# A change to a kernel

A Trainium2 kernel in raw Bass. Each change is traced through the code before it is run; then its result is given, and at the end why.

## The inputs

From the reference program:

~~~python
kernel_name = 'mk_macaron_d1_jaxref_r8_a7ddfe'
_drawn_inputs = setup_inputs
def setup_inputs(seed: int=0):
    np.random.seed(seed)
    _w = jnp.asarray
    def _L0_attn_setup():
        import jax, jax.numpy as jnp
        import numpy as np
        H = 32
        DN = 128
        DR = 64
        DV = 128
        DQ = DN + DR
        HID = 512
        NEG_INF = -1e+30
        key = jax.random.key(seed)
        k0, k1, k2, k3 = jax.random.split(key, 4)
        B, S = (4, 128)
        hidden_states = jax.random.normal(k0, (B, S, HID), dtype=jnp.float32)
        wq = jax.random.normal(k1, (HID, H * DQ), dtype=jnp.float32) * 0.02
        wkv = jax.random.normal(k2, (HID, H * (DN + DV) + DR), dtype=jnp.float32) * 0.02
        wo = jax.random.normal(k3, (H * DV, HID), dtype=jnp.float32) * 0.02
        return {'hidden_states': hidden_states, 'wq': wq, 'wkv': wkv, 'wo': wo}
    _L0_attn_in = _L0_attn_setup()
    def _L0_ffn_setup():
        import jax, jax.numpy as jnp
        import numpy as np
        BATCH, SEQ, D = (2, 256, 512)
        K, TOPK, RANK = (64, 16, 16)
        ALPHA = 32.0
        SCALING = ALPHA / RANK
        key = jax.random.key(seed)
        k1, k2, k3, k4 = jax.random.split(key, 4)
        x = jax.random.normal(k1, (BATCH, SEQ, D), dtype=jnp.float32)
        A = jax.random.normal(k2, (K, RANK, D), dtype=jnp.float32) * 0.02
        B = jax.random.normal(k3, (K, D, RANK), dtype=jnp.float32) * 0.02
        Wr = jax.random.normal(k4, (K, D), dtype=jnp.float32) * 0.02
        return {'x': x, 'A': A, 'B': B, 'Wr': Wr}
    _L0_ffn_in = _L0_ffn_setup()
    _d = {'L0_attn_hidden_states': _L0_attn_in['hidden_states'], 'L0_attn_wq': _L0_attn_in['wq'], 'L0_attn_wkv': _L0_attn_in['wkv'], 'L0_attn_wo': _L0_attn_in['wo'], 'L0_ffn_A': _L0_ffn_in['A'], 'L0_ffn_B': _L0_ffn_in['B'], 'L0_ffn_Wr': _L0_ffn_in['Wr']}
    _x0 = _d['L0_attn_hidden_states']
    _d['L0_attn_hidden_states'] = jax.random.normal(jax.random.fold_in(jax.random.key(seed), 1), (4, 256, 512), dtype=_x0.dtype)
    del _x0
    return _d
def setup_inputs(seed=0):
    import zlib
    import numpy as np
    out = dict(_drawn_inputs(seed))
    spreads = {}
    factors = {'L0_attn_wq': 4.189, 'L0_ffn_A': 2.73, 'L0_ffn_Wr': 2.896}
    for name, (base, spread) in spreads.items():
        noise = np.random.default_rng([zlib.crc32(name.encode()), seed]).standard_normal(out[name].shape)
        drawn = base * np.exp(spread * noise) if base else spread * noise
        out[name] = jnp.asarray(drawn.astype(out[name].dtype))
    for name, factor in factors.items():
        out[name] = (out[name] * factor).astype(out[name].dtype)
    return out
~~~

## The kernel

This version passes the check below. Parts that the changes do not touch are left out, as marked.

~~~python
from contextlib import ExitStack
import concourse.bass as bass
from concourse import mybir
F32 = mybir.dt.float32
F32R = mybir.dt.float32r
ALU = mybir.AluOpType
ACT = mybir.ActivationFunctionType
P = 128
D = 512
KD = D // P
TOKENS = 1024
NT = TOKENS // P
SEQ = 256
HALF = TOKENS // 2
TH = NT // 2
HEADS = 32
DH = 128
PAIRS = HEADS // 2
EXPERTS = 64
RANK = 16
TOPK = 16
KR = EXPERTS * RANK
NR = KR // P
UPW = EXPERTS + KR
# ... lines 25 to 30 stand in the diff
A21 = S3
KIND = {"q": 0, "k": 1}
GROUPS = 4
VOPS = 7
V_WEIGHT = (A11, A12, S2, S3, A22, S1, S4)
# ... lines 36 to 45 left out
def build_macaron(nc, x_in, up_w, down_w, wqk, wv, wo, out):
    ctx = ExitStack()
    with ctx:
        base = 2048
        where = {}
        def place(name, shape, dtype, at=None):
            nonlocal base
            size = 4
            for n in shape[1:]:
                size *= n
            off = base if at is None else at
            if at is None:
                base += -(-size // 32) * 32
            where[name] = off
            return nc.alloc_sbuf_tensor_at(name, shape, dtype, offset=off)
# ... lines 61 to 70 left out
        upT_hi = place("upT_hi", [P, KD, UPW], F32R)
        upT_lo = place("upT_lo", [P, KD, UPW], F32R)
# ... lines 73 to 76 left out
        s1 = place("s1", [P, HALF], F32)
        s2 = place("s2", [P, HALF], F32)
        s7 = {g: place(f"s7{g}", [P, HALF], F32) for g in "qk"}
        xa = place("xa", [P, D], F32)
# ... lines 81 to 100 left out
        at = where["upT_hi"]
# ... lines 102 to 107 left out
        at = where["downT_hi"]
# ... lines 109 to 117 left out
        hT_hi = place("hT_hi", [P, NR, P], F32R, at=where["v"])
        hT_lo = place("hT_lo", [P, NR, P], F32R, at=where["v"] + 4 * NR * P)
        hg = place("hg", [P, KR], F32, at=where["v_raw"])
# ... lines 121 to 126 stand in the diff
        at = where["upT_hi"] + 16 * D + 56 * D
        ring.append(place("ring2", [P, 2, 2, D], F32R, at=at))
        vs2 = place("vs2", [P, TH, D], F32, at=at + 16 * D)
        vs17 = place("vs17", [P, TH, D], F32, at=where["s1"])
# ... lines 131 to 134 left out
        keep_v = nc.dram_tensor("keep_v", [PAIRS, 2, 2, P, 2 * 2 * DH], F32, kind="Internal").ap()
        keep_vraw = nc.dram_tensor("keep_vraw", [PAIRS, 2, 2, P, 2 * DH], F32, kind="Internal").ap()
# ... lines 137 to 139 left out
        upT_raw = place("upT_raw", [P, KD, UPW], F32, at=where["xc_lo"] + 4 * 2 * HALF * B12)
        upT2_hi = place("upT2_hi", [P, KD, UPW], F32R, at=where["xc_hi"])
        upT2_lo = place("upT2_lo", [P, KD, UPW], F32R, at=where["xc_hi"] + 4 * KD * UPW)
        downT2_hi = place("downT2_hi", [P, NR, D], F32R, at=where["xc_hi"] + 8 * KD * UPW)
        downT2_lo = place("downT2_lo", [P, NR, D], F32R, at=where["xc_hi"] + 8 * KD * UPW + 4 * NR * D)
        keep_up = [nc.dram_tensor(f"keep_up{i}", [P, KD * UPW], F32, kind="Internal").ap() for i in range(2)]
        keep_down = [nc.dram_tensor(f"keep_down{i}", [P, NR * D], F32, kind="Internal").ap() for i in range(2)]
# ... lines 147 to 152 stand in the diff
            down0_loaded down1_loaded down2_loaded down3_loaded
            wo_loaded w_loaded out_stored v0_loaded v1_loaded
            warm_zeroed consts_zeroed consts_ready half_ready
            up_hi up_split down_hi down_split
            stats_a stats_b var_a var_b vareps_a vareps_b rstd_a rstd_b xn_ready xa_ready
# ... lines 158 to 170 left out
        up_loaded = [s[f"up{k}_loaded"] for k in range(KD)]
# ... lines 172 to 179 left out
        def mm3(dst, a_hi, a_lo, b_hi, b_lo, first, last, onto=False):
            nc.tensor.matmul(dst, a_hi, b_lo, start=first, stop=False, skip_group_check=onto)
            nc.tensor.matmul(dst, a_lo, b_hi, start=False, stop=False, skip_group_check=onto)
            return nc.tensor.matmul(dst, a_hi, b_hi, start=False, stop=last, skip_group_check=onto)
        def pe_ffn_transpose(pe, n):
            pe.wait_ge(s["xn_ready"], n + 1)
            for k in range(KD):
                last = nc.tensor.transpose(tb[:, k * P:(k + 1) * P], xn[:, k * P:(k + 1) * P], ident[:])
            last.then_inc(s["xT_ready"], 1)
# ... lines 189 to 196 stand in the diff
                        last.then_inc(s["up_ready"], 1)
        def pe_ffn_up(pe, n, used=None, again=False):
            u_hi, u_lo = (upT2_hi, upT2_lo) if again else (upT_hi, upT_lo)
            pe.wait_ge(s["xT_split"], n + 1)
            for c, (a, b) in enumerate(CHUNKS):
                if used is not None and c < 2:
                    pe.wait_ge(s["fill_done"], used - 1 + c)
                for k in range(KD):
# ... lines 205 to 210 stand in the diff
                if i == 0 or c != before:
                    pe.wait_ge(s["hg_ready"], 3 * n + c + 1)
                before = c
                last = nc.tensor.transpose(eb[i // 4][:, (i % 4) * P:(i % 4 + 1) * P],
                                           hg[:, i * P:(i + 1) * P], ident[:])
                if i % 4 == 3:
                    last.then_inc(s["hT_ready"], 1)
        def pe_ffn_down(pe, n, dst=fb, first=False, last_tile=False, again=False):
            d_hi, d_lo = (downT2_hi, downT2_lo) if again else (downT_hi, downT_lo)
            if not first and not last_tile:
                pe.wait_ge(s["combined"], n)
            for i in range(NR):
                if first and i % 2 == 0:
                    pe.wait_ge(s["down_split"], i // 2 + 1)
                if i % 4 == 0:
                    pe.wait_ge(s["hT_split"], 2 * n + 1 + i // 4)
                last = mm3(dst[:, :], hT_hi[:, i, :], hT_lo[:, i, :],
                           d_hi[:, i, :], d_lo[:, i, :], i == 0, i == NR - 1)
            last.then_inc(s["down_ready"], 1)
        def pe_att_transpose(pe, t, first=False, dst=lb):
            pe.wait_ge(s["xa_ready"], t + 1)
            if not first:
                pe.wait_ge(s["xaT_split"], t)
            for k in range(KD):
                last = nc.tensor.transpose(dst[:, k * P:(k + 1) * P], xa[:, k * P:(k + 1) * P], ident[:])
            last.then_inc(s["xaT_ready"], 1)
# ... lines 237 to 283 left out
        def pe_v(pe, g, i, c):
            n = VOPS * g + i
            if c == 0:
                pe.wait_ge(s["v_weight_split"], n + 1)
# ... lines 288 to 297 left out
            elif i == 2:
                pe.wait_ge(s["v_snap1"], TH * g + c + 1)
# ... lines 300 to 304 left out
            elif i == 4:
                pe.wait_ge(s["v_snap7"], TH * g + c + 1)
            elif i == 5:
                pe.wait_ge(s["v_snap2"], TH * g + c + 1)
# ... lines 309 to 317 left out
        def pe_output(pe, p, t):
            if t >= 2 or not isinstance(p, int) or p > 0:
                pe.wait_ge(s["fill_done"], 8 * p + t - 1)
            for h in range(2):
                last = mm3(fp[t % 2][:, :], attT_hi[:, h, t * P:(t + 1) * P],
                           attT_lo[:, h, t * P:(t + 1) * P], wo_hi[:, h, :], wo_lo[:, h, :],
                           h == 0, h == 1)
            last.then_inc(s["fill_ready"], 1)
# ... lines 326 to 337 left out
        def pe_prob_transpose(pe, u):
            for b in range(2):
                pe.wait_ge(s["p_ready"], 4 * u + 2 * b + 2)
                for i in range(3):
                    last = nc.tensor.transpose(sp[b][:, i * P:(i + 1) * P],
                                               prob[:, b, i * P:(i + 1) * P], ident[:])
                last.then_inc(s["pT_ready"], 1)
        def pe_attend(pe, p, j):
# ... lines 346 to 354 left out
            for b in range(2):
# ... lines 356 to 358 left out
                last = nc.tensor.matmul(pv[:, b * SEQ + P:(b + 1) * SEQ], v_raw[:, half, b, cols],
                                        pT_raw[:, b, :], start=False, stop=True)
            last.then_inc(s["av_ready"], 1)
        def out_tiles(p, j):
            return (p, (0, 1)) if j == 3 else (p - 1, (2 * j + 2, 2 * j + 3))
        def pe_pair(pe, p, first=False, final=False):
            for j in range(4):
# ... lines 366 to 381 left out
                if out:
                    if j == 3:
                        pe.wait_ge(s["wo_split"], p + 1)
# ... lines 385 to 391 stand in the diff
                    if j == 0:
                        pe_m6(pe, "q", p + 1)
                        pe_m7(pe, "q", p + 1)
                    elif j == 1:
                        pe_m2(pe, "k", p + 1)
                        pe_m6(pe, "k", p + 1)
                    elif j == 2:
# ... lines 399 to 405 stand in the diff
                    pe_scores(pe, p, j + 1)
                elif not final:
# ... lines 408 to 410 left out
        def act_copy(dst, src):
            return nc.scalar.copy(dst, src)
# ... lines 413 to 419 stand in the diff
            for i in range(2):
                act.wait_ge(s["hT_ready"], 2 * n + i + 1)
                act_copy(hT_hi[:, 4 * i:4 * i + 4, :].rearrange("p k t -> p (k t)"),
# ... lines 423 to 427 left out
        def act_att_transposed(act, t):
            act.wait_ge(s["xaT_ready"], t + 1)
            act_copy(xc_hi[:, B11:B21 + 1, :, bass.ds(t * P, P)].rearrange("p i k t -> p (i k) t"),
                     lb[:, :].rearrange("p (k t) -> p k t", k=KD)).then_inc(s["xaT_hi_done"], 1)
        def act_att_transposed_half1(act, t, src=lb):
            cols = slice((t - TH) * P, (t - TH + 1) * P)
            act.wait_ge(s["xaT_ready"], t + 1)
            act_copy(half1_raw[:, :, :, cols].rearrange("p i k t -> p (i k) t"),
                     src[:, :].rearrange("p (k t) -> p k t", k=KD))
            act_copy(xc_hi[:, B12:B22 + 1, :, cols].rearrange("p i k t -> p (i k) t"),
                     src[:, :].rearrange("p (k t) -> p k t", k=KD)).then_inc(s["xaT_hi_done"], 1)
        def act_combined(act, t):
            cols = slice((t - TH) * P, (t - TH + 1) * P)
            act.wait_ge(s["comb_step"], 6 * (t - TH + 1))
            act_copy(xc_hi[:, T1:N4 + 1, :, cols].rearrange("p i k t -> p (i k) t"),
                     comb_raw[:, :, :, cols].rearrange("p i k t -> p (i k) t")).then_inc(s["comb_hi"], 1)
# ... lines 444 to 457 left out
        def act_rounded(g, i, src):
            act_copy(raw[g][:, i, :].rearrange("p (b t) -> p b t", b=2), first_blocks(src))
            act_copy(unit_tile(hi, g, i), to_split(src, g)).then_inc(s[f"{g}_hi_done"], 1)
        def act_snap1(act, g, p):
# ... lines 462 to 466 left out
            act_copy(s1[:, :], acc[g][:, :]).then_inc(s[f"{g}_snap"], 1)
        def act_snap2(act, g, p):
# ... lines 469 to 473 left out
            act_copy(s2[:, :], acc[g][:, :]).then_inc(s[f"{g}_snap"], 1)
        def act_snap7(act, g, p):
# ... lines 476 to 478 left out
            act_copy(s7[g][:, :], yz[:, :]).then_inc(s[f"{g}_snap"], 1)
# ... lines 480 to 501 left out
        def act_v_weight(act, n):
            g, i = n // VOPS, n % VOPS
            if n >= SLOTS:
                g0, i0 = (n - SLOTS) // VOPS, (n - SLOTS) % VOPS
                act.wait_ge(s[v_ready(i0)], v_count(g0, i0, TH - 1))
            else:
                act.wait_ge(s["down_ready"], NT)
                act.wait_ge(s["kept"], 64)
            act.wait_ge(s["stage_v_loaded"], 16 * (g + 1))
            if V_WEIGHT[i] in (S1, S2, S3, S4):
                act.wait_ge(s["v_weight_sum"], 4 * g + {S1: 1, S2: 2, S3: 3, S4: 4}[V_WEIGHT[i]])
            act_copy(ring[n % SLOTS][:, 0, :, :], stage_v[min(g, 1)][:, V_WEIGHT[i], :, :]).then_inc(s["v_weight_hi"], 1)
        def act_v_snap(act, g, i, c):
            name, dst = {0: ("v_snap1", vs17), 2: ("v_snap2", vs2), 3: ("v_snap7", vs17)}[i]
# ... lines 516 to 523 left out
        def act_v_high(act, g, block, c):
# ... lines 525 to 529 left out
            act_copy(out_high(block, c, 0), v_src(block, c)).then_inc(s["v_hi_done"], 1)
        def act_v_plain(act, g, c):
            act.wait_ge(s["vx_ready"], v_count(g, 6, c))
            wait_stored(act, g, 3, c)
            act_copy(out_plain(3, c), v_src(3, c)).then_inc(s["v_raw12"], 1)
# ... lines 535 to 564 left out
        def act_prob_transposed(act, u):
            for b in range(2):
                act.wait_ge(s["pT_ready"], 2 * u + b + 1)
                act_copy(pT_raw[:, b, :], sp[b][:, 2 * P:3 * P])
                act_copy(pT_hi[:, b, :], sp[b][:, 0:2 * P]).then_inc(s["pT_hi_done"], 1)
        def act_attended(act, p, j):
# ... lines 571 to 575 left out
            act_copy(attT_hi[:, head, half * HALF:(half + 1) * HALF], pv[:, :]).then_inc(s["av_hi_done"], 1)
        def act_pair(act, p, first=False, final=False):
# ... lines 578 to 612 left out
        def dve_stats(dve, n, which, src):
            stats, var = (s["stats_a"], s["var_a"]) if which == 0 else (s["stats_b"], s["var_b"])
            nc.vector.bn_stats(st[which][:, :], src).then_inc(stats, 1)
            wait_alone(dve, stats, n + 1)
            nc.vector.bn_aggr(mv[which][:, :], st[which][:, :]).then_inc(var, 1)
        def dve_normalise(dve, n, which, src):
            dst, root, done = ((xn, s["rstd_a"], s["xn_ready"]) if which == 0
                               else (xa, s["rstd_b"], s["xa_ready"]))
# ... lines 621 to 627 stand in the diff
        def dve_att_transposed(dve, t):
            dve.wait_ge(s["xaT_hi_done"], t + 1)
            lo(xc_lo[:, B11:B21 + 1, :, bass.ds(t * P, P)].rearrange("p i k t -> p (i k) t"),
               lb[:, :].rearrange("p (k t) -> p k t", k=KD),
               xc_hi[:, B11:B21 + 1, :, bass.ds(t * P, P)].rearrange("p i k t -> p (i k) t")).then_inc(s["xaT_split"], 1)
        def dve_att_transposed_half1(dve, t):
            h = t - TH
            cols = slice(h * P, (h + 1) * P)
            b12, b22 = half1_raw[:, 0, :, cols], half1_raw[:, 1, :, cols]
            t1, t2, t3, n4 = (comb_raw[:, i, :, cols] for i in range(4))
            n = 6 * h
            def f32(tile, i):
                return tile[:, i, :, cols].bitcast(F32)
            dve.wait_ge(s["xaT_hi_done"], t + 1)
            nc.vector.tensor_tensor(t1, b12, f32(xc_hi, B11), ALU.subtract).then_inc(s["comb_step"], 1)
            nc.vector.tensor_tensor(t3, b22, b12, ALU.subtract).then_inc(s["comb_step"], 1)
            dve.wait_ge(s["comb_step"], n + 1)
            nc.vector.tensor_tensor(t1, t1, f32(xc_lo, B11), ALU.subtract).then_inc(s["comb_step"], 1)
            dve.wait_ge(s["comb_step"], n + 3)
            nc.vector.tensor_tensor(t2, b22, t1, ALU.subtract).then_inc(s["comb_step"], 1)
            dve.wait_ge(s["comb_step"], n + 4)
            nc.vector.tensor_tensor(n4, f32(xc_hi, B21), t2, ALU.subtract).then_inc(s["comb_step"], 1)
            lo(xc_lo[:, B12:B22 + 1, :, cols].rearrange("p i k t -> p (i k) t"),
               half1_raw[:, :, :, cols].rearrange("p i k t -> p (i k) t"),
               xc_hi[:, B12:B22 + 1, :, cols].rearrange("p i k t -> p (i k) t")).then_inc(s["xaT_split"], 1)
            dve.wait_ge(s["comb_step"], n + 5)
            nc.vector.tensor_tensor(n4, n4, f32(xc_lo, B21), ALU.add).then_inc(s["comb_step"], 1)
        def dve_combined(dve, t):
            cols = slice((t - TH) * P, (t - TH + 1) * P)
            dve.wait_ge(s["comb_hi"], t - TH + 1)
            lo(xc_lo[:, T1:N4 + 1, :, cols].rearrange("p i k t -> p (i k) t"),
               comb_raw[:, :, :, cols].rearrange("p i k t -> p (i k) t"),
               xc_hi[:, T1:N4 + 1, :, cols].rearrange("p i k t -> p (i k) t")).then_inc(s["comb_split"], 1)
        def dve_gated_transposed(dve, n):
            for i in range(2):
# ... lines 663 to 669 stand in the diff
                step[0] = step[0] + 1
                wait_alone(dve, s["route_step"], step[0])
            dve.wait_ge(s["up_ready"], 3 * n + 1)
            chained(nc.vector.tensor_copy(scs[:, :], ub[0][:, 0:EXPERTS]))
# ... lines 674 to 682 left out
            for c, (a, b) in enumerate(CHUNKS):
                a0 = max(a, EXPERTS)
                e0, ne = (a0 - EXPERTS) // RANK, (b - a0) // RANK
                dve.wait_ge(s["up_ready"], 3 * n + c + 1)
                nc.vector.tensor_tensor(
                    hg[:, e0 * RANK:(e0 + ne) * RANK].rearrange("p (e r) -> p e r", r=RANK),
                    ub[c][:, a0 - a:b - a].rearrange("p (e r) -> p e r", r=RANK),
                    gate[:, e0:e0 + ne].unsqueeze(2).to_broadcast([P, ne, RANK]), ALU.mult).then_inc(s["hg_ready"], 1)
        def dve_gate_inverse(dve, n):
            if not isinstance(n, int) or n > 0:
                dve.wait_ge(s["combined"], n)
            nc.vector.reciprocal(ginv[:, :], gsum[:, :]).then_inc(s["ginv_ready"], 1)
        def dve_combine(dve, n, t, src=fb):
            dve.wait_ge(s["down_ready"], n + 1)
            dve.wait_ge(s["ginv_ready"], n + 1)
            nc.vector.scalar_tensor_tensor(x[:, bass.ds(t, 1), :].rearrange("p o d -> p (o d)"), src[:, :], ginv[:, :],
                                           x[:, bass.ds(t, 1), :].rearrange("p o d -> p (o d)"),
                                           ALU.mult, ALU.add).then_inc(s["combined"], 1)
        def xt(t):
            return x[:, bass.ds(t, 1), :].rearrange("p o d -> p (o d)")
        def dve_softmax_max(dve, u):
            for b in range(2):
                wait_alone(dve, s["scores_ready"], 2 * u + b + 1)
                for i, (a, e) in enumerate(((0, P), (P, 3 * P))):
                    c = 2 * b + i
                    nc.vector.tensor_tensor_reduce(
                        out=sp[b][:, a:e], in0=sp[b][:, a:e], in1=mask[:, a:e], scale=-SCALE,
                        scalar=BIG, op0=ALU.add, op1=ALU.min,
                        accum_out=nmax[:, c:c + 1]).then_inc(s["smax_ready"], 1)
# ... lines 712 to 720 left out
        def dve_low(dve, g, p, i, src):
            dve.wait_ge(s[f"{g}_hi_done"], 4 * p + i + 1)
            lo(unit_tile(lo_t, g, i), to_split(src, g), unit_tile(hi, g, i)).then_inc(s[f"{g}_split"], 1)
        def dve_c11_sum(dve, g, p):
            dve.wait_ge(s[f"{g}y_ready"], 3 * p + 1)
            wait_alone(dve, s[f"{g}_snap"], 3 * p + 1)
            nc.vector.tensor_tensor(yz[:, :], yz[:, :], s1[:, :], ALU.add).then_inc(s[f"{g}_sum"], 1)
# ... lines 728 to 743 left out
        def dve_v_sum(dve, g, block, c):
            i = (1, 4, 5)[block]
            dve.wait_ge(s[v_ready(i)], v_count(g, i, c))
            dve.wait_ge(s[("v_snap1", "v_snap2", "v_snap7")[block]], TH * g + c + 1)
            a = v_bank(i, c)[:, :].rearrange("p (h n) -> p h n", h=2)
            b = (vs2 if block == 1 else vs17)[:, c, :].rearrange("p (h n) -> p h n", h=2)
            if c % 2 == 0:
                dst = v_src(block, c)
            else:
                wait_stored(dve, g, block, c)
                dst = out_plain(block, c)
            nc.vector.tensor_tensor(dst, a, b, ALU.add).then_inc(s["v_sum"], 1)
# ... lines 756 to 772 left out
        def dve_output(dve, p, t):
            dve.wait_ge(s["fill_ready"], 8 * p + t + 1)
            nc.vector.tensor_tensor(x[:, t, :], fp[t % 2][:, :], x[:, t, :], ALU.add).then_inc(s["fill_done"], 1)
# ... lines 776 to 785 left out
        def dve_pair(dve, p, first=False, final=False):
            for j in range(4):
# ... lines 788 to 798 left out
                if not final:
# ... lines 800 to 803 left out
                    elif j == 2:
                        dve_c22(dve, "q", p + 1)
                    else:
                        dve_c22(dve, "k", p + 1)
# ... lines 808 to 814 stand in the diff
                    if j == 1:
                        dve_c11(dve, "k", p + 1)
                    elif j == 2:
# ... lines 818 to 833 stand in the diff
            wait_alone(pool, var, n + 1)
            nc.gpsimd.tensor_scalar(ve[which][:, :], mv[which][:, 1:2], EPS, 1.0, ALU.add,
# ... lines 836 to 839 left out
        def pool_split(pool, hi, lo_, raw, hi_done, hi_count, done):
            nc.gpsimd.tensor_copy(hi, raw).then_inc(hi_done, 1)
            pool.wait_ge(hi_done, hi_count)
            nc.gpsimd.tensor_tensor(lo_, raw, hi.bitcast(F32), ALU.subtract).then_inc(done, 1)
# ... lines 844 to 860 left out
        def pool_w_split(pool, g, p, part):
# ... lines 862 to 866 left out
            if not isinstance(p, int) or p > 0:
                wait_alone(pool, s[f"{g}x_ready"], 4 * p - 1 + part)
# ... lines 869 to 872 left out
        V_SUMS = ((S1, A21, A22, ALU.add, 0), (S2, S1, A11, ALU.subtract, 1),
                  (S3, A11, A21, ALU.subtract, 0), (S4, A12, S2, ALU.subtract, 2))
        def pool_v_sum(pool, g, n, slices=1):
            t = stage_v[min(g, 1)]
            dst, a, b, op, after = V_SUMS[n]
# ... lines 878 to 880 left out
            step = 2 // slices
            for k in range(0, 2, step):
# ... lines 883 to 894 stand in the diff
                pool.wait_ge(s["stage_v_loaded"], 16)
            else:
                pool.wait_ge(s["up_ready"], 3 * NT)
                pool.wait_ge(s["kept"], 64)
            nc.gpsimd.tensor_copy(r[:, 0, :, :], t[:, V_WEIGHT[n], :, :]).then_inc(s["v_weight_hi"], 1)
            pool.wait_ge(s["v_weight_hi"], n + 1)
            for k in range(2):
                last = nc.gpsimd.tensor_tensor(r[:, 1, k, :], t[:, V_WEIGHT[n], k, :],
                                               r[:, 0, k, :].bitcast(F32), ALU.subtract)
            last.then_inc(s["v_weight_split"], 1)
        def pool_w_first(pool, g, n):
# ... lines 906 to 911 left out
            last = nc.gpsimd.tensor_tensor(w_lo[g][:, a:a + 2, :].rearrange("p i n -> p (i n)"),
                                           stage_w[:, a:a + 2, :].rearrange("p i n -> p (i n)"),
                                           w_hi[g][:, a:a + 2, :].rearrange("p i n -> p (i n)").bitcast(F32),
                                           ALU.subtract)
            if n == 2:
                last.then_inc(s[f"w{g}_split"], 1)
        def pool_v_phase(pool):
# ... lines 919 to 927 stand in the diff
                            pool_v_sum(pool, g + 1, 0)
                            pool_v_sum(pool, g + 1, 1)
                        elif j == 6:
# ... lines 931 to 940 left out
        def pool_c22(pool, g, p):
            pool.wait_ge(s[f"{g}_hi_done"], 4 * p + 3)
            nc.gpsimd.tensor_tensor(unit_tile(lo_t, g, 2), to_split(s7[g][:, :], g),
                                    unit_tile(hi, g, 2).bitcast(F32), ALU.subtract).then_inc(s[f"{g}22_split"], 1)
# ... lines 945 to 948 left out
        def pool_pair(pool, p, first=False, last_w=False, final=False):
# ... lines 950 to 975 left out
        def store_v(sp_, g, block):
            row, half = V_BLOCKS[block]
            for c in range(TH):
# ... lines 979 to 984 left out
                for h in range(2):
                    pair = 4 * g + 2 * row + h
                    if c % 2 == 0:
                        dst, src = keep_v[pair, half, c // 2], out_hl[block % 2][:, c // 2, h, :, :].rearrange("p l n -> p (l n)").bitcast(F32)
                    else:
                        dst, src = keep_vraw[pair, half, c // 2], out_raw[block % 2][:, c // 2, h, :]
                    sp_.dma_start(dst, src).then_inc(s[f"stored{block % 2}_{c}"], 16)
# ... lines 992 to 1012 left out
        def _(sync):
            sync.dma_start(x[:, 0, :], x_in[0]).then_inc(s["x0_loaded"], 16)
            for k in range(KD):
                sync.dma_start(upT_raw[:, k, :], up_w[:, k, :]).then_inc(up_loaded[k], 16)
# ... lines 1017 to 1019 left out
                               down_chunk(down_w, c)).then_inc(down_loaded[c], 16)
            sync.dma_start(x[:, 2:NT, :], x_in[2:NT].rearrange("t p d -> p t d")).then_inc(s["xr_loaded"], 16)
# ... lines 1022 to 1028 stand in the diff
            for i, t in enumerate((downT_hi, downT_lo)):
                sync.dma_start(keep_down[i], t[:, :, :].rearrange("p k n -> p (k n)").bitcast(F32)).then_inc(s["kept"], 16)
            sync.wait_ge(s["kept"], 64)
            sync.wait_ge(s["down_ready"], NT)
            load_stage_v(sync, 1)
            for g in range(GROUPS):
                store_v(sync, g, 0)
                if 0 < g < GROUPS - 1:
                    sync.wait_ge(s["v_weight_split"], VOPS * g + 5)
# ... lines 1038 to 1046 left out
            for i in range(2):
                for c in range(TH):
                    sync.wait_ge(s[f"stored{i}_{c}"], 32 * 2 * GROUPS)
# ... lines 1050 to 1056 left out
            sync.wait_ge(s["kx_ready"], 4 * PAIRS)
# ... lines 1058 to 1061 left out
            with sync.Fori(0, NT) as t:
                sync.wait_ge(s["combined"], NT + 1 + t)
# ... lines 1064 to 1066 left out
        def _(pool):
            nc.gpsimd.memset(xa[:, 0:P], 0.0).then_inc(s["warm_zeroed"], 1)
# ... lines 1069 to 1076 left out
            for c in (0, 2 * P):
                nc.gpsimd.affine_select(out=mask[:, c:c + P], in_=mask[:, c:c + P], compare_op=ALU.is_ge,
# ... lines 1079 to 1090 stand in the diff
            pool_v_sum(pool, 0, 0, slices=2)
            pool_rstd(pool, 1, 1)
            pool_rstd(pool, 4, 0)
            pool_v_sum(pool, 0, 1, slices=2)
            pool_v_sum(pool, 0, 2, slices=2)
# ... lines 1096 to 1114 left out
            for c in range(TH):
                pool.wait_ge(s[f"stored0_{c}"], 32 * 2 * GROUPS)
# ... lines 1117 to 1125 left out
        def _(pe):
            pe.wait_ge(s["warm_zeroed"], 1)
            for _ in range(WARM):
                nc.tensor.matmul(lb[:, 0:P], xa[:, 0:P], xa[:, 0:P], start=True, stop=True)
# ... lines 1130 to 1141 stand in the diff
            pe_ffn_down(pe, 1)
            with pe.Fori(3, NT - 1) as t:
                pe_ffn_gated_transpose(pe, t - 1)
                pe_ffn_up(pe, t)
                pe_ffn_transpose(pe, t + 1)
# ... lines 1147 to 1155 left out
            pe_att_transpose(pe, NT - 2)
            pe_ffn_down(pe, NT - 1)
# ... lines 1158 to 1167 stand in the diff
            for g in range(GROUPS):
                for i in range(2 if g == 0 else 0, VOPS):
                    for c in range(TH):
                        if g == 0 and i == 2:
                            pe.wait_ge(s["comb_split"], c + 1)
                        pe_v(pe, g, i, c)
            pe.wait_ge(s["v_low"], low_count(GROUPS - 1, 2, 2))
# ... lines 1175 to 1183 left out
            pe.wait_ge(s["v_low"], 8 * GROUPS)
            pe.wait_ge(s["v_raw12"], 2 * GROUPS)
# ... lines 1186 to 1190 left out
            pe_m3(pe, "k", 0)
            pe_pair(pe, 0, first=True)
# ... lines 1193 to 1201 stand in the diff
            pe_ffn_transpose(pe, NT + 1)
            pe.wait_ge(s["downagain_loaded"], 32)
            with pe.Fori(1, NT - 1) as t:
                pe_ffn_gated_transpose(pe, t + NT - 1)
                pe_ffn_up(pe, t + NT, again=True)
# ... lines 1207 to 1209 left out
            pe_ffn_up(pe, 2 * NT - 1, again=True)
            pe_ffn_down(pe, 2 * NT - 2, again=True)
            pe_ffn_gated_transpose(pe, 2 * NT - 1)
# ... lines 1213 to 1227 stand in the diff
            act_gate_exp(act, 1)
            act_ffn_transposed(act, 2)
# ... lines 1230 to 1250 left out
            act_att_transposed_half1(act, NT - 2)
            act_combined(act, NT - 2)
# ... lines 1253 to 1263 stand in the diff
            act_c11(act, "q", 0)
            act_snap1(act, "k", 0)
# ... lines 1266 to 1292 left out
        @block.vector
        def _(dve):
# ... lines 1295 to 1310 stand in the diff
                    dve_gated_transposed(dve, n - 1)
# ... lines 1312 to 1336 stand in the diff
            with dve.Fori(3, NT - 2) as t:
                step(t, t)
                stats_after(t - 1)
            step(NT - 2, NT - 2, half1=True)
# ... lines 1341 to 1346 left out
            dve_combined(dve, NT - 3)
            dve_att_transposed_half1(dve, NT - 2)
            dve_combine(dve, NT - 1, NT - 1)
            stats_after(NT - 1)
# ... lines 1351 to 1363 stand in the diff
                dve.wait_ge(s[f"stored0_{c}"], 32 * 2 * GROUPS)
            dve_c11(dve, "q", 0)
# ... lines 1366 to 1377 left out
            dve_c12(dve, "k", 0)
            dve_pair(dve, 0, first=True)
# ... lines 1380 to 1387 stand in the diff
            with dve.Fori(1, NT - 1) as t:
                step(t, t + NT, att=False)
            step(NT - 1, 2 * NT - 1, att=False, last=True)
# ... lines 1391 to 1393 left out
def kernel(L0_attn_hidden_states, L0_attn_wq, L0_attn_wkv, L0_attn_wo, L0_ffn_A, L0_ffn_B, L0_ffn_Wr):
# ... lines 1395 to 1401 left out
    down = b.transpose(0, 2, 1).reshape(NR, P, D).transpose(1, 0, 2)
# ... lines 1403 to 1417 left out
~~~

## The check

Each version is built for the chip and then run in the instruction-level simulator with its race detector on. The run must end, and the outputs must be finite and agree with the reference within bounds. A version can fail by a data race, a semaphore race, a deadlock, NaN or inf, wrong values, a read of memory that it has not written, or a refusal by the build. The simulator fills memory that was never written with NaN and refuses most reads of bytes that still belong to an earlier tile.

## Change 1, to the kernel above

~~~diff
--- before.py
+++ after.py
@@ -25,6 +25,7 @@
 WARM = 10
 DC = 4
 CHUNKS = ((0, 384), (384, 768), (768, UPW))
+FIRST = ((0, 384), (384, UPW))
 HEAD = (0, 1, 1, 0)
 B11, B21, B12, B22, T1, T2, T3, N4 = range(8)
 S3, A11, A12, A22, S1, S2, S4 = range(7)
@@ -121,6 +122,8 @@
         xT_hi = place("xT_hi", [P, KD, P], F32R, at=where["s7q"])
         xT_lo = place("xT_lo", [P, KD, P], F32R, at=where["s7k"])
         xn = place("xn", [P, D], F32, at=where["s2"])
+        xT1_hi = place("xT1_hi", [P, KD, P], F32R, at=where["s1"])
+        xT1_lo = place("xT1_lo", [P, KD, P], F32R, at=where["xa"])
         stage_v = [place("stage_v0", [P, 7, 2, D], F32, at=where["wq_hi"]),
                    place("stage_v1", [P, 7, 2, D], F32, at=where["upT_hi"] + 16 * D)]
         ring = [ring0, place("ring1", [P, 2, 2, D], F32R, at=where["upT_hi"])]
@@ -147,6 +150,7 @@
         bank = [ctx.enter_context(nc.psum_tensor(f"bank{i}", [P, 512], F32)) for i in range(8)]
         sp, acc, fp, yz, pv = bank[0:2], {"q": bank[2], "k": bank[3]}, bank[4:6], bank[6], bank[7]
         eb, tb, fb, ub, lb = bank[0:2], bank[2], bank[3], bank[4:7], bank[7]
+        ub2 = [lb, fb, ub[2]]
         vacc = [bank[4], bank[5], bank[0], bank[7]]
         vyz = [bank[2], bank[3], bank[6], bank[1]]
         names = """x0_loaded x1_loaded xr_loaded up0_loaded up1_loaded up2_loaded up3_loaded
@@ -189,8 +193,13 @@
         def pe_ffn_up_first(pe):
             pe.wait_ge(s["xT_split"], 1)
             for k in range(KD):
-                pe.wait_ge(s["up_split"], k + 1)
+                if k == KD - 1:
+                    pe_ffn_transpose(pe, 1)
                 for c, (a, b) in enumerate(CHUNKS):
+                    if c == 0:
+                        pe.wait_ge(s["up_split"], k + 1 if k == 0 else k + 2)
+                    elif k == 0 and c == 1:
+                        pe.wait_ge(s["up_split"], 2)
                     last = mm3(ub[c][:, 0:b - a], xT_hi[:, k, :], xT_lo[:, k, :],
                                upT_hi[:, k, a:b], upT_lo[:, k, a:b], k == 0, k == KD - 1)
                     if k == KD - 1:
@@ -205,6 +214,15 @@
                     last = mm3(ub[c][:, 0:b - a], xT_hi[:, k, :], xT_lo[:, k, :],
                                u_hi[:, k, a:b], u_lo[:, k, a:b], k == 0, k == KD - 1)
                 last.then_inc(s["up_ready"], 1)
+        def pe_ffn_up_second(pe, c):
+            pe.wait_ge(s["xT_split"], 2)
+            a, b = CHUNKS[c]
+            if c == 2:
+                pe.wait_ge(s["hg_ready"], 3)
+            for k in range(KD):
+                last = mm3(ub2[c][:, 0:b - a], xT1_hi[:, k, :], xT1_lo[:, k, :],
+                           upT_hi[:, k, a:b], upT_lo[:, k, a:b], k == 0, k == KD - 1)
+            last.then_inc(s["up_ready"], 1)
         def pe_ffn_gated_transpose(pe, n):
             for i in range(NR):
                 c = next(c for c, (a, b) in enumerate(CHUNKS) if EXPERTS + (i + 1) * P <= b)
@@ -385,7 +403,7 @@
                     if j in (1, 3):
                         pe.wait_ge(s["av_split"], 4 * po + (4 if j == 1 else 2))
                     pe_output(pe, po, ta)
-                    if j < 2:
+                    if j < 2 and not final:
                         pe_output(pe, po, tb_)
                 pe_prob_transpose(pe, u)
                 if not final:
@@ -399,7 +417,7 @@
                         pe_m4(pe, "k", p + 1)
                     else:
                         pe_m3(pe, "k", p + 1)
-                if out and j >= 2:
+                if out and (j >= 2 or final):
                     pe_output(pe, po, tb_)
                 if j < 3:
                     pe.wait_ge(s["pT_split"], 2 * u + 2)
@@ -413,7 +431,7 @@
         def act_down_hi(act, c):
             act.wait_ge(down_loaded[c], 16)
             act_copy(down_chunk(downT_hi, c), down_chunk(downT_raw, c)).then_inc(s["down_hi"], 1)
-        def act_ffn_transposed(act, n):
+        def act_ffn_transposed(act, n, xT_hi=xT_hi):
             act.wait_ge(s["xT_ready"], n + 1)
             act_copy(xT_hi[:, :, :].rearrange("p k t -> p (k t)"), tb[:, :]).then_inc(s["xT_hi_done"], 1)
         def act_gated_transposed(act, n):
@@ -621,7 +639,7 @@
             dve.wait_ge(root, n + 1)
             nc.vector.tensor_scalar(dst[:, :], src, mv[which][:, 0:1], rstd[which][:, :],
                                     ALU.subtract, ALU.mult).then_inc(done, 1)
-        def dve_ffn_transposed(dve, n):
+        def dve_ffn_transposed(dve, n, xT_hi=xT_hi, xT_lo=xT_lo):
             dve.wait_ge(s["xT_hi_done"], n + 1)
             lo(xT_lo[:, :, :].rearrange("p k t -> p (k t)"), tb[:, :],
                xT_hi[:, :, :].rearrange("p k t -> p (k t)")).then_inc(s["xT_split"], 1)
@@ -663,7 +681,7 @@
                 dve.wait_ge(s["hT_hi_done"], 2 * n + i + 1)
                 lo(hT_lo[:, 4 * i:4 * i + 4, :].rearrange("p k t -> p (k t)"), eb[i][:, :],
                    hT_hi[:, 4 * i:4 * i + 4, :].rearrange("p k t -> p (k t)")).then_inc(s["hT_split"], 1)
-        def dve_route(dve, n):
+        def dve_route(dve, n, ub=ub):
             step = [5 * n]
             def chained(ins):
                 ins.then_inc(s["route_step"], 1)
@@ -808,7 +826,7 @@
                         dve_c12(dve, "q", p + 1)
                 if out:
                     dve_output(dve, po, ta)
-                    if j < 2:
+                    if j < 2 and not final:
                         dve_output(dve, po, tb_)
                 dve_prob_transposed(dve, u)
                 if not final:
@@ -818,16 +836,18 @@
                         dve_c21(dve, "k", p + 1)
                     elif j == 3:
                         dve_c12(dve, "k", p + 1)
-                if out and j >= 2:
+                if final and j < 3:
+                    dve_softmax_max(dve, u + 1)
+                if out and (j >= 2 or final):
                     dve_output(dve, po, tb_)
                 if final and j == 3:
                     dve.wait_ge(s["fill_done"], 8 * p + 1)
                     dve_stats(dve, NT, 0, x[:, 0, :])
-                    dve_normalise(dve, NT, 0, x[:, 0, :])
-                else:
+                elif not final:
                     dve_softmax_max(dve, u + 1)
             if final:
                 dve_attended(dve, p, 3)
+                dve_normalise(dve, NT, 0, x[:, 0, :])
         def pool_rstd(pool, n, which):
             var, vareps, done = ((s["var_a"], s["vareps_a"], s["rstd_a"]) if which == 0
                                  else (s["var_b"], s["vareps_b"], s["rstd_b"]))
@@ -883,12 +903,15 @@
                 last = nc.gpsimd.tensor_tensor(t[:, dst, k:k + step, :], t[:, a, k:k + step, :],
                                                t[:, b, k:k + step, :], op)
             last.then_inc(s["v_weight_sum"], 1)
-        def pool_v_weight(pool, n):
+        def pool_v_weight(pool, n, slices=1):
             g, i = n // VOPS, n % VOPS
             pool.wait_ge(s["v_weight_hi"], n + 1)
             r = ring[n % SLOTS]
-            nc.gpsimd.tensor_tensor(r[:, 1, :, :], stage_v[min(g, 1)][:, V_WEIGHT[i], :, :],
-                                    r[:, 0, :, :].bitcast(F32), ALU.subtract).then_inc(s["v_weight_split"], 1)
+            step = 2 // slices
+            for k in range(0, 2, step):
+                last = nc.gpsimd.tensor_tensor(r[:, 1, k:k + step, :], stage_v[min(g, 1)][:, V_WEIGHT[i], k:k + step, :],
+                                               r[:, 0, k:k + step, :].bitcast(F32), ALU.subtract)
+            last.then_inc(s["v_weight_split"], 1)
         def pool_v_first(pool, n):
             r, t = ring[n], stage_v[0]
             if n == 0:
@@ -919,9 +942,13 @@
             for g in range(GROUPS):
                 first_w = {1: "q", 2: "k"}.get(g)
                 for j in range(VOPS):
-                    if VOPS * g + j == 1:
-                        pool.wait_ge(s["comb_split"], TH)
-                    if VOPS * g + j + 2 < VOPS * GROUPS:
+                    if VOPS * g + j == 0:
+                        pool.wait_ge(s["comb_split"], TH - 1)
+                        pool_v_weight(pool, 2, slices=2)
+                    elif VOPS * g + j == 1:
+                        pool.wait_ge(s["comb_step"], 6 * TH)
+                        pool_v_weight(pool, 3)
+                    elif VOPS * g + j + 2 < VOPS * GROUPS:
                         pool_v_weight(pool, VOPS * g + j + 2)
                     if g + 1 < GROUPS:
                         if j == 5:
@@ -1022,7 +1049,7 @@
             load_stage_v(sync, 0)
             load_w(sync, "q", 0)
             load_wo(sync, 0)
-            sync.wait_ge(s["up_split"], KD)
+            sync.wait_ge(s["up_split"], KD + 1)
             for i, t in enumerate((upT_hi, upT_lo)):
                 sync.dma_start(keep_up[i], t[:, :, :].rearrange("p k n -> p (k n)").bitcast(F32)).then_inc(s["kept"], 16)
             sync.wait_ge(s["down_split"], DC)
@@ -1079,12 +1106,13 @@
                                         fill=MASKED, base=0, pattern=[[-1, P]],
                                         channel_multiplier=1).then_inc(s["consts_ready"], 1)
             pool_rstd(pool, 1, 0)
+            pool.wait_ge(s["xn_ready"], 2)
             for c in range(DC):
                 pool.wait_ge(s["down_hi"], c + 1)
                 nc.gpsimd.tensor_tensor(down_chunk(downT_lo, c), down_chunk(downT_raw, c),
                                         down_chunk(downT_hi, c).bitcast(F32),
                                         ALU.subtract).then_inc(s["down_split"], 1)
-            pool.wait_ge(s["up_split"], KD)
+            pool.wait_ge(s["up_split"], KD + 1)
             pool_rstd(pool, 2, 0)
             pool_rstd(pool, 0, 1)
             pool_rstd(pool, 3, 0)
@@ -1130,12 +1158,14 @@
             pe.wait_ge(s["consts_ready"], 1)
             pe_ffn_transpose(pe, 0)
             pe_ffn_up_first(pe)
-            pe_ffn_transpose(pe, 1)
+            pe_ffn_up_second(pe, 0)
+            pe_ffn_up_second(pe, 1)
             pe_ffn_gated_transpose(pe, 0)
-            pe_ffn_up(pe, 1)
+            pe_ffn_up_second(pe, 2)
             pe_ffn_transpose(pe, 2)
-            pe_ffn_down(pe, 0, first=True)
+            pe_ffn_down(pe, 0, dst=ub[0], first=True)
             pe_ffn_gated_transpose(pe, 1)
+            pe.wait_ge(s["combined"], 1)
             pe_ffn_up(pe, 2)
             pe_ffn_transpose(pe, 3)
             pe_att_transpose(pe, 0, first=True)
@@ -1158,10 +1188,10 @@
             pe_v(pe, 0, 0, 2)
             pe.wait_ge(s["xaT_hi_done"], NT - 1)
             pe_v(pe, 0, 0, 3)
+            pe_att_transpose(pe, NT - 1, dst=vyz[3])
             pe_v(pe, 0, 1, 0)
             pe.wait_ge(s["combined"], NT)
             pe_v(pe, 0, 1, 1)
-            pe_att_transpose(pe, NT - 1, dst=vyz[3])
             pe_v(pe, 0, 1, 2)
             pe.wait_ge(s["xaT_hi_done"], NT)
             pe_v(pe, 0, 1, 3)
@@ -1193,9 +1223,11 @@
             with pe.Fori(1, PAIRS - 1) as p:
                 pe_pair(pe, p)
             pe_pair(pe, PAIRS - 1, final=True)
+            for t in (2, 3):
+                pe_output(pe, PAIRS - 1, t)
             pe_ffn_transpose(pe, NT)
             pe.wait_ge(s["av_split"], 4 * PAIRS)
-            for t in range(2, NT):
+            for t in range(4, NT):
                 pe_output(pe, PAIRS - 1, t)
             pe.wait_ge(s["upagain_loaded"], 32)
             pe_ffn_up(pe, NT, used=8 * PAIRS, again=True)
@@ -1213,15 +1245,19 @@
             pe_ffn_down(pe, 2 * NT - 1, dst=lb, last_tile=True, again=True)
         @block.scalar
         def _(act):
-            for k in range(KD):
+            act.wait_ge(up_loaded[0], 16)
+            for part in range(2):
+                a, b = FIRST[part]
+                act_copy(upT_hi[:, 0, a:b], upT_raw[:, 0, a:b]).then_inc(s["up_hi"], 1)
+                if part == 0:
+                    act_ffn_transposed(act, 0)
+            for k in range(1, KD):
                 act.wait_ge(up_loaded[k], 16)
                 act_copy(upT_hi[:, k, :], upT_raw[:, k, :]).then_inc(s["up_hi"], 1)
-                if k == 0:
-                    act_ffn_transposed(act, 0)
             act_down_hi(act, 0)
+            act_ffn_transposed(act, 1, xT1_hi)
             act_down_hi(act, 1)
             act_gate_exp(act, 0)
-            act_ffn_transposed(act, 1)
             act_down_hi(act, 2)
             act_down_hi(act, 3)
             act_gated_transposed(act, 0)
@@ -1253,11 +1289,11 @@
             act_v_weight(act, 2)
             act_v_snap(act, 0, 0, 2)
             act_v_snap(act, 0, 0, 3)
+            act_att_transposed_half1(act, NT - 1, src=vyz[3])
+            act_v_weight(act, 3)
             act_v_high(act, 0, 0, 0)
-            act_att_transposed_half1(act, NT - 1, src=vyz[3])
+            act_combined(act, NT - 1)
             act_v_high(act, 0, 0, 2)
-            act_combined(act, NT - 1)
-            act_v_weight(act, 3)
             for g in range(GROUPS):
                 act_v_group(act, g)
             act_snap1(act, "q", 0)
@@ -1295,16 +1331,23 @@
             dve.wait_ge(s["x0_loaded"], 16)
             dve_stats(dve, 0, 0, x[:, 0, :])
             dve_normalise(dve, 0, 0, x[:, 0, :])
-            for k in range(KD):
-                dve.wait_ge(s["up_hi"], k + 1)
+            for part, (a, b) in enumerate(FIRST):
+                dve.wait_ge(s["up_hi"], part + 1)
+                nc.vector.tensor_tensor(upT_lo[:, 0, a:b], upT_raw[:, 0, a:b], upT_hi[:, 0, a:b].bitcast(F32),
+                                        ALU.subtract).then_inc(s["up_split"], 1)
+                if part == 0:
+                    dve_ffn_transposed(dve, 0)
+            for k in range(1, KD):
+                dve.wait_ge(s["up_hi"], k + 2)
                 nc.vector.tensor_tensor(upT_lo[:, k, :], upT_raw[:, k, :], upT_hi[:, k, :].bitcast(F32),
                                         ALU.subtract).then_inc(s["up_split"], 1)
-                if k == 0:
-                    dve_ffn_transposed(dve, 0)
                 if k == KD - 2:
                     dve.wait_ge(s["x1_loaded"], 16)
                     dve_stats(dve, 1, 0, x[:, 1, :])
-            def step(t, n, att=True, last=False, early=False, stats=True, half1=False, combined=None):
+            dve_normalise(dve, 1, 0, x[:, 1, :])
+            dve_ffn_transposed(dve, 1, xT1_hi, xT1_lo)
+            def step(t, n, att=True, last=False, early=False, stats=True, half1=False, combined=None, opening=False,
+                     src=ub, down=fb):
                 if not last and stats:
                     dve_stats(dve, n + 1, 0, xt(t + 1))
                 if not early:
@@ -1312,25 +1355,25 @@
                     dve_gate_inverse(dve, n - 1)
                 if combined is not None:
                     dve_combined(dve, combined)
-                if not last:
+                if not last and not opening:
                     dve_normalise(dve, n + 1, 0, xt(t + 1))
                 if att:
                     dve_normalise(dve, t - 2, 1, xt(t - 2))
-                dve_route(dve, n)
-                if not last:
+                dve_route(dve, n, src)
+                if not last and not opening:
                     dve_ffn_transposed(dve, n + 1)
                 if half1:
                     dve_att_transposed_half1(dve, t - 2)
                 elif att:
                     dve_att_transposed(dve, t - 2)
                 if not early:
-                    dve_combine(dve, n - 1, t - 1)
+                    dve_combine(dve, n - 1, t - 1, down)
             def stats_after(t):
                 wait_alone(dve, s["combined"], t + 1)
                 dve_stats(dve, t, 1, xt(t))
-            step(0, 0, att=False, early=True, stats=False)
+            step(0, 0, att=False, early=True, stats=False, opening=True)
             dve.wait_ge(s["xr_loaded"], 16)
-            step(1, 1, att=False)
+            step(1, 1, att=False, src=ub2, down=ub[0])
             stats_after(0)
             step(2, 2)
             stats_after(1)
@@ -1351,13 +1394,13 @@
             dve_normalise(dve, NT - 1, 1, x[:, NT - 1, :])
             dve_combined(dve, NT - 2)
             dve_v_sum(dve, 0, 0, 0)
+            dve_att_transposed_half1(dve, NT - 1)
             dve_v_sum(dve, 0, 0, 1)
             dve_v_low(dve, 0, 0, 0)
-            dve_att_transposed_half1(dve, NT - 1)
+            dve_combined(dve, NT - 1)
             dve_v_sum(dve, 0, 0, 2)
             dve_v_sum(dve, 0, 0, 3)
             dve_v_low(dve, 0, 0, 2)
-            dve_combined(dve, NT - 1)
             for g in range(GROUPS):
                 dve_v_group(dve, g)
             for c in range(TH):
@@ -1380,8 +1423,10 @@
             with dve.Fori(1, PAIRS - 1) as p:
                 dve_pair(dve, p)
             dve_pair(dve, PAIRS - 1, final=True)
+            dve_output(dve, PAIRS - 1, 2)
+            dve_output(dve, PAIRS - 1, 3)
             dve_ffn_transposed(dve, NT)
-            for t in range(2, NT):
+            for t in range(4, NT):
                 dve_output(dve, PAIRS - 1, t)
             dve.wait_ge(s["fill_done"], 8 * PAIRS)
             step(0, NT, att=False, early=True)
~~~

### Trace

1. Hunks in order.
   - `FIRST` is added: (0,384), (384,1088).
   - `xT1_hi` goes on s1 and `xT1_lo` on xa. `ub2` is banks 7, 3, 6.
   - `pe_ffn_up_first` takes tile 1's transpose inside it and counts `up_split` to 5. `pe_ffn_up_second` is new.
   - The final pair moves `tb_` outputs, `dve_softmax_max` and `dve_normalise`.
   - `act_ffn_transposed`, `dve_ffn_transposed` and `dve_route` gain parameters.
   - `pool_v_weight` gains slices. Pool's V-phase waits change to `comb_split` 3 and `comb_step` 24.
   - The sync and pool `up_split` waits become KD+1. Pool waits `xn_ready` 2.
   - The PE opening is reordered, and down 0 goes to `ub[0]` (bank 4).
   - Tile 7's attention transpose, its copies and its combinations move earlier on PE, ACT and DVE.
   - The tail outputs 2 and 3 move before the FFN transpose.

2. Sizes. `xT1_hi` is 4·128·4 = 2048 bytes, as are s1 (512·4) and xa (512·4). The overlays add no space. Default arguments such as `xT_hi=xT_hi` bind at the def, and those names already exist there.

3. Do the `up_split` counts agree? DVE increments part 0 → 1, part 1 → 2, k=1 → 3, k=2 → 4, k=3 → 5. PE at k=0 waits 1 for chunk 0 (columns 0–384, exactly FIRST[0]) and 2 for chunk 1; chunk 2 follows. At k=1 it waits 3, at k=3 it waits 5. `up_hi` is 1, 2, then `k + 2` = 3..5. All agree, and sync and pool wait 5.

4. Can the opening deadlock? ACT does part 0, then waits `xT_ready` 1, which PE gives after `xn_ready` 1. DVE's `dve_ffn_transposed(0)` waits `xT_hi_done` 1. PE's transpose 1 at k=3 waits `xn_ready` 2. DVE supplies that after upT_lo k=3 and `rstd_a` 2, from `pool_rstd(pool, 1, 0)`, which stands before pool's new wait. ACT's `act_ffn_transposed(act, 1, xT1_hi)` needs only that transpose and down chunk 0's load. The chain is acyclic.

5. Is xn or tb overwritten too early by tile 1? DVE normalises into xn after its own wait on `xT_hi_done` 1, hence after PE read xn. PE rewrites tb after `xT_split` 1, so both readers are done.

6. Who else holds xa and s1? Warm matmuls read xa before transpose 1 on PE, and `xT1_lo` is written after `xT_hi_done` 2, which follows them. The next xa writer is `dve_normalise(0, 1)` in step 2. It needs `rstd_b` 1, hence stats after `combined` 1, hence `down_ready` 1; PE issues down 0 after `pe_ffn_up_second(pe, 2)`. Matmuls complete in program order by the Trainium skill's TensorE page, so the reads are over. vs17 on s1 is written far later. Overlays in left-out lines cannot be checked.

7. Does early `up_ready` break a hidden order on hg? Formerly `up_ready` 4 followed gated transpose 0; now 4 and 5 precede it, and route 1 writes hg chunk 0 after `up_ready` 4. That would overwrite tile 0's hg. However, step 1 runs `dve_gated_transposed(dve, n - 1)` before the route, waiting `hT_hi_done` 1 and 2. ACT gives the second after `hT_ready` 2, incremented on i = 7. All eight transposes have read hg, so this hazard is covered.

8. Banks in the opening.
   - up_second(0) writes bank 7, last used by the warm matmuls. up_second(1) writes bank 3, otherwise unused so far.
   - up_second(2) writes bank 6 after `hg_ready` 3, so route 0 has finished reading it.
   - Down 0 in bank 4 follows gated transpose 0, which waited `hg_ready` 3. It is read by `dve_combine` with `down=ub[0]`.
   - `pe_ffn_up(pe, 2)` rewrites bank 4 after the new `pe.wait_ge(s["combined"], 1)`, and bank 6 after `hg_ready` 6 in gated transpose 1.
   - `pe_att_transpose(pe, 0, first=True)` writes bank 7 after that same `hg_ready` 6.
   - Down 1 writes bank 3 after `hg_ready` 6 too, and step 2 combines from the default fb.
   - Whether `act_gate_exp` reads scs or a PSUM bank directly is in left-out lines.

9. Counts for tile 1. up_second gives `up_ready` 4, 5, 6 and route 1 waits 3+c+1 = 4, 5, 6. DVE in step 1 does stats 2, gated 0, inverse 0, normalise 2 (xn free since `xT_hi_done` 2), route 1 from ub2, transposed 2, combine 0. PE does second(2), transpose 2 (`xn_ready` 3), down 0 (`hT_split` 1, 2), gated 1. ACT runs gate_exp 1 before transposed 2, while DVE's route 1 comes before its transposed 2. No cycle appears.

10. V phase on PE: tile 7's transpose goes into bank 1 before `pe_v(0,1,0)`. Has bank 1 been released? It was eb[1]; down 7 waited `hT_split` 16, so ACT and DVE are done. `xa_ready` 8 follows `combined` 8 on DVE, and nothing there needs `pe_v(0,1,0)` first, since the normalise precedes `dve_v_sum(0,0,0)`. The later `xaT_hi_done` NT wait before `pe_v(0,1,3)` still protects the bank for ACT's two copies.

11. V phase on ACT and DVE, by hand.
    - ACT: snap 3, half1(7), weight 3, high 0, combined 7, high 2. Weight 3 reuses a ring slot and waits for the earlier user's `v_ready` through `n >= SLOTS`. It needs `v_weight_sum` 3, which pool gave before this phase.
    - DVE: sum 0, half1(7), sum 1, low 0 (needs ACT high 0), combined 7 (needs ACT combined 7, which needs `comb_step` 24 from half1), sum 2, sum 3, low 2.
    - High 0 comes before combined on ACT, and low 0 before combined on DVE. The chain advances. High's exact wait line is left out.

12. Pool's loop. Index 0 waits `comb_split` 3, which `dve_combined(dve, NT - 2)` gives before `v_sum`, then splits weight 2 (`v_weight_hi` 3). Index 1 waits `comb_step` 24 and splits weight 3 (`v_weight_hi` 4, after ACT's slot wait). Index 2 onward takes the elif, so nothing is doubled or skipped. Only the last slice increments; each core serves its partitions of both slices in order. PE still waits `comb_split` c+1 at i=2.

13. Final pair. At j=0 PE issues output 2, prob transpose, output 3, scores 1. DVE does output 2, pT, softmax 1, output 3. Output 3 on PE waits `fill_done` 8po+2, already given, so scores 1 is issued without needing DVE's output 3. At j=1 output 4 waits 8po+3 and output 5 waits 8po+4, after DVE's output 3. At j=3 outputs 0 and 1 keep their order, and no softmax is run. attT for tile 3 is read in the place j=2 already used for tile 7; pe_attend's call is left out.

14. Tail. PE outputs 2 and 3 need half 0, covered by `av_split` 4p+2 at j=3, and `fill_done` 8p+1 and 8p+2 from DVE's outputs 0 and 1. DVE then does attended 3, normalise, outputs 2 and 3, transposed; PE's transpose waits `xn_ready` 9. Output 4 waits 8p+3, DVE's output 2. This closes, and the remaining loops start at 4 on both engines.

15. Weighing: no fault is found. The riskiest access is route 1's early write of hg, closed by `dve.wait_ge(s["hT_hi_done"], 2 * n + i + 1)`. Next is bank 4's reuse, closed by the added `combined` wait. Residual doubt lies in the left-out gate_exp and overlay lines. The forecast is that the version passes.

Verdict before the run: it passes the check (chance of passing: 86 in 100).

### Result

The version passed the check. It also gave the right result on a Trainium2 chip.

## Why change 1 passed

A near version failed with a data race:

~~~text
RaceCondition: Single-core race (core 0)
WRITE(xT_hi_111) without proper synchronization with prior op READ(xT_hi_111) which is PE instruction #54, but this WRITE is only synchronized with PE instructions through #45.
Prior Instruction I-1046 :  PE Matmult out=[dt.float32@bank6_set:[[512, 128], [1, 320]]] in=[dt.float32r@upT_hi_59_set+4032:[[4352, 128], [1, 320]], dt.float32r@xT_hi_111_set+384:[[512, 128], [1, 128]]] start_tensor_calc=False stop_tensor_calc=True tile_size=(128, 128) tile_position=(0, 0)  update:S[up_ready]++1
[cut]
~~~

From that version to this one:

~~~diff
--- before.py
+++ after.py
@@ -123,4 +123,6 @@
         xT_lo = place("xT_lo", [P, KD, P], F32R, at=where["s7k"])
         xn = place("xn", [P, D], F32, at=where["s2"])
+        xT1_hi = place("xT1_hi", [P, KD, P], F32R, at=where["s1"])
+        xT1_lo = place("xT1_lo", [P, KD, P], F32R, at=where["xa"])
         stage_v = [place("stage_v0", [P, 7, 2, D], F32, at=where["wq_hi"]),
                    place("stage_v1", [P, 7, 2, D], F32, at=where["upT_hi"] + 16 * D)]
@@ -219,5 +221,5 @@
                 pe.wait_ge(s["hg_ready"], 3)
             for k in range(KD):
-                last = mm3(ub2[c][:, 0:b - a], xT_hi[:, k, :], xT_lo[:, k, :],
+                last = mm3(ub2[c][:, 0:b - a], xT1_hi[:, k, :], xT1_lo[:, k, :],
                            upT_hi[:, k, a:b], upT_lo[:, k, a:b], k == 0, k == KD - 1)
             last.then_inc(s["up_ready"], 1)
@@ -430,5 +432,5 @@
             act.wait_ge(down_loaded[c], 16)
             act_copy(down_chunk(downT_hi, c), down_chunk(downT_raw, c)).then_inc(s["down_hi"], 1)
-        def act_ffn_transposed(act, n):
+        def act_ffn_transposed(act, n, xT_hi=xT_hi):
             act.wait_ge(s["xT_ready"], n + 1)
             act_copy(xT_hi[:, :, :].rearrange("p k t -> p (k t)"), tb[:, :]).then_inc(s["xT_hi_done"], 1)
@@ -638,5 +640,5 @@
             nc.vector.tensor_scalar(dst[:, :], src, mv[which][:, 0:1], rstd[which][:, :],
                                     ALU.subtract, ALU.mult).then_inc(done, 1)
-        def dve_ffn_transposed(dve, n):
+        def dve_ffn_transposed(dve, n, xT_hi=xT_hi, xT_lo=xT_lo):
             dve.wait_ge(s["xT_hi_done"], n + 1)
             lo(xT_lo[:, :, :].rearrange("p k t -> p (k t)"), tb[:, :],
@@ -1254,5 +1256,5 @@
                 act_copy(upT_hi[:, k, :], upT_raw[:, k, :]).then_inc(s["up_hi"], 1)
             act_down_hi(act, 0)
-            act_ffn_transposed(act, 1)
+            act_ffn_transposed(act, 1, xT1_hi)
             act_down_hi(act, 1)
             act_gate_exp(act, 0)
@@ -1344,5 +1346,5 @@
                     dve_stats(dve, 1, 0, x[:, 1, :])
             dve_normalise(dve, 1, 0, x[:, 1, :])
-            dve_ffn_transposed(dve, 1)
+            dve_ffn_transposed(dve, 1, xT1_hi, xT1_lo)
             def step(t, n, att=True, last=False, early=False, stats=True, half1=False, combined=None, opening=False,
                      src=ub, down=fb):
~~~

The weak point is tile 1's transpose, now issued inside `pe_ffn_up_first` at `k == KD - 1`, before tile 0's last nine matmuls (3 chunks × 3). Its `xT_ready` 2 releases `act_ffn_transposed(act, 1, ...)` while those matmuls still have to read `xT_hi[:, 3, :]` and `xT_lo[:, 3, :]`.

This version sends tile 1 to `xT1_hi` and `xT1_lo`, so tile 1's copy and split no longer write what those matmuls read. The next writer of `xT_hi`, tile 2, waits for a transpose issued after `pe_ffn_up_first`.

The near version kept `xT_hi` for tile 1. Its message fits: I-1046 reads `xT_hi` at +384 (k = 3), 320 columns (chunk 2) into bank6, and increments `up_ready`. It is PE #54. The write is ordered only through #45, likely the last transpose, since 45 + 9 = 54. The printed part of the message does not name the writing instruction; it is likely ACT's copy. DVE's `xT_lo` write has the same shape, but no run shows it.

Before the change, `pe_ffn_transpose(pe, 1)` stood after `pe_ffn_up_first(pe)`, so the same wait covered every read.

The deciding rule comes from code and message: a wait covers only PE instructions up to the one that increments. The skill pages add that matmuls complete in program order.

The trace in hindsight. The deciding hazard was only half treated. Step 5 asked whether xn and tb are overwritten early by tile 1, and step 6 cleared the new buffers' overlap with xa through `combined` 1. No step said why tile 1 needs its own xT buffers, namely the nine matmuls still to read `xT_hi` and `xT_lo`. Step 15 ranked `hg` as riskiest; its closing line, the `hT_hi_done` wait, does hold.

Doubts about `act_gate_exp` (step 8), high's wait line (step 11) and `pe_attend`'s call (step 13), and the unseen overlays (step 6), rested on left-out lines. The passing run reports no fault there in the simulator, and the chip result was right.

To carry over. When a producer's signal is moved ahead of work that still reads a shared buffer, list the reads issued after the signal, and check that whatever it releases writes a different buffer or waits for those reads.
